# A change to a kernel

A Trainium2 kernel in raw Bass. Each change is traced through the code before it is run; then its result is given, and at the end why.

## The inputs

From the reference program:

~~~python
kernel_name = 'mk_seq_preln_d2_jaxref_r8_1499e8'
~~~

The reference program's inputs, by name, type and shape:

~~~text
L0_attn_hidden_states: float32 [4, 1024, 128]
L0_attn_wq: float32 [128, 128]
L0_attn_bq: float32 [128]
L0_attn_wk: float32 [128, 128]
L0_attn_bk: float32 [128]
L0_attn_wv: float32 [128, 128]
L0_attn_bv: float32 [128]
L0_attn_wo: float32 [128, 128]
L0_attn_bo: float32 [128]
L0_attn_wfq: float32 [128, 128]
L0_attn_bfq: float32 [128]
L0_attn_wfg: float32 [128, 128]
L0_attn_bfg: float32 [128]
L0_attn_up: float32 [16, 1, 8]
L0_attn_uz: float32 [16, 1, 8]
L0_ffn_gate_w: float32 [64, 128]
L0_ffn_gate_b: float32 [64]
L0_ffn_w1: float32 [64, 88, 128]
L0_ffn_w2: float32 [64, 128, 88]
L0_ffn_w3: float32 [64, 88, 128]
L0_ffn_ws1: float32 [176, 128]
L0_ffn_ws2: float32 [128, 176]
L0_ffn_ws3: float32 [176, 128]
L1_attn_ln1_g: float32 [128]
L1_attn_ln1_b: float32 [128]
L1_attn_wq: float32 [128, 128]
L1_attn_wk: float32 [128, 128]
L1_attn_wv: float32 [128, 128]
L1_attn_wo: float32 [128, 128]
L1_attn_bo: float32 [128]
L1_attn_ln2_g: float32 [128]
L1_attn_ln2_b: float32 [128]
L1_attn_w_ff1: float32 [128, 512]
L1_attn_b_ff1: float32 [512]
L1_attn_w_ff2: float32 [512, 128]
L1_attn_b_ff2: float32 [128]
L1_attn_w_d: float32 [128, 128]
L1_attn_b_d: float32 [128]
L1_ffn_router_w: float32 [8, 128]
L1_ffn_gate_w: float32 [8, 128, 256]
L1_ffn_gate_b: float32 [8, 256]
L1_ffn_up_w: float32 [8, 128, 256]
L1_ffn_up_b: float32 [8, 256]
L1_ffn_down_w: float32 [8, 256, 128]
L1_ffn_down_b: float32 [8, 128]
~~~

## The kernel

This version passes the check below. Parts that the changes do not touch are left out, as marked.

~~~python
from contextlib import ExitStack, contextmanager
import concourse.bass as bass
from concourse import mybir
F32 = mybir.dt.float32
F32R = mybir.dt.float32r
BF16 = mybir.dt.bfloat16
I32 = mybir.dt.int32
U32 = mybir.dt.uint32
ALU = mybir.AluOpType
ACT = mybir.ActivationFunctionType
X_AXIS = mybir.AxisListType.X
P = 128
D = 128
B, S = 4, 1024
NT = B * S // P
TB = S // P
H0, DH0 = 16, 8
GH = 4
NG = H0 // GH
R = 32
EPS = 1e-5
START = 1
E1, F1 = 8, 256
LS = 2
TPS = (2 * B * S // LS - E1) // P + E1
SLOT = D + 2
# ... lines 27 to 33 left out
    def __init__(self, eng, sem, base=0, alone=False):
        self.eng, self.sem, self.base, self.alone, self.n = eng, sem, base, alone, 0
    def done(self, ins):
        ins.then_inc(self.sem, 1)
        self.n += 1
    def settle(self):
        self.eng.wait_ge(self.sem, self.base + self.n)
        if self.alone:
            stand_alone(self.eng)
    def do(self, ins):
        self.done(ins)
        self.settle()
def project_batches(nc, t, sem, ps):
    ctx = ExitStack()
    with ctx:
        def sb(name, shape, dt=F32):
            return ctx.enter_context(nc.sbuf_tensor(name, shape, dt))
# ... lines 51 to 55 left out
        stats = sb("stats", [P, NT, 6])
        mv = sb("mv", [P, NT, 2])
        rstd = sb("rstd", [P, NT])
# ... lines 59 to 62 left out
        cT = sb("cT", [P, S])
# ... lines 64 to 69 left out
        X, qkv, gco, tp = t["X"], t["qkv"], t["gco"], t["tp"]
# ... lines 71 to 73 left out
        st_own, init, fin, rst, trd, turned, xts = (sem("p1_" + n) for n in (
            "stat_steps", "dve_first_steps", "coefficients", "rstd_ready", "xn_ready", "xn_turned", "xn_copied"))
# ... lines 76 to 79 left out
        block = ctx.enter_context(nc.Block())
        STAT_STEPS, FIN_STEPS = TB + 2, 6
# ... lines 82 to 181 left out
            def turned_rows(b):
                for c in range(2):
                    a.wait_ge(turned, 2 * b + c + 1)
                    a.activation(xT[:, b % 2, c * 512:(c + 1) * 512], tp[:, c * 512:(c + 1) * 512],
                                 ACT.Copy).then_inc(xts, 1)
# ... lines 187 to 207 left out
            def turn(b):
                for i in range(TB):
                    if i % (TB // 2) == 0:
                        e.wait_ge(trd, 2 * b + i // (TB // 2) + 1)
                    last = e.transpose(tp[:, i * P:(i + 1) * P], xn[:, b % 2, i, :], t["ident_sb"][:])
                    if i % (TB // 2) == TB // 2 - 1:
                        last.then_inc(turned, 1)
# ... lines 215 to 257 left out
    tmp = scaled[:].rearrange("p t (h d) -> p t h d", h=GH)
# ... lines 259 to 290 left out
    def __init__(self, events, after=None, b=None):
        self.events, self.after = sorted(events, key=lambda x: x[0]), after
# ... lines 293 to 315 left out
def attend(nc, t, sem, ps):
    ctx = ExitStack()
    with ctx:
        def sb(name, shape, dt=F32):
            return ctx.enter_context(nc.sbuf_tensor(name, shape, dt))
        STEPS = 16
# ... lines 322 to 330 left out
        mx, rowmax = sb("mx", [P, GH, TB, 2]), sb("rowmax", [P, GH, TB])
# ... lines 332 to 335 left out
        att = t["att"]
        qrow, krow, vaug, zeros = (t[n] for n in ("qrow", "krow", "vaug", "zeros"))
        pool_own = t["rows_steps"]
# ... lines 339 to 344 left out
        block = ctx.enter_context(nc.Block())
# ... lines 346 to 361 left out
        ALL, EARLY, LATE = range(STEPS), range(LEAD), range(LEAD, STEPS)
        FIRST = [(-40 + 0.1 * i, "QQKK"[i], 0, i % 2) for i in range(4)] + maxima(0, ALL)\
# ... lines 364 to 391 left out
        for r in (first_ring, batch0, ring_of(1, False, False)):
            assert all(x[1] == "X" for x in r.events[-Ring.BANKS:])
        def batches(eng, body):
            body(0, True, False)
            with eng.Fori(1, B - 1) as b:
                body(b, False, False)
            body(B - 1, False, True)
        @block.sync
# ... lines 400 to 405 stand in the diff
            assert PADS * PAD_ROWS * P == SLOT_ROWS and PADS == 2 * B * NG and SLOT_ROWS >= LS * SET_ROWS
            pads = t["pads"][:].rearrange("p n d -> p (n d)")
            def pad(n):
                sp.dma_start(slots[:, bass.ds(n * (PAD_ROWS * SLOT), PAD_ROWS * SLOT)], pads)\
                    .then_inc(zeroed, 16)
            W = zeros.shape[1]
# ... lines 412 to 442 left out
        def _(e):
            def event(b, ring, n):
# ... lines 445 to 447 left out
                bank = tp[ring.bank(n)]
# ... lines 449 to 477 left out
                else:
                    e.wait_ge(pool_own, (b * NG + u + 1) * POOL_STEPS)
                    src = {"Q": qrow, "K": krow}[kind]
# ... lines 481 to 485 left out
            def score_step(b, n, first):
                g, hf, kt, pair = n // 32, n // 16 % 2, n // 2 % 8, n % 2
# ... lines 488 to 537 left out
        def _(a):
            def operands(b, ring, n):
# ... lines 540 to 542 left out
                if kind == "M":
                    if ring.after is not None and (ring is not batch0 or u >= 2):
                        a.wait_ge(m_in, (b * NG + u - 1) * 16 * GH)
                    a.activation(mT[u % 2][:], bank[0:GH * 2 * TB, 0:P], ACT.Copy).then_inc(m_copied, 1)
                else:
                    dst = {"Q": qT, "K": kT}[kind][u % NG]
                    a.activation(dst[:, c * 512:(c + 1) * 512], bank[:], ACT.Copy).then_inc(qk_copied, 1)
            def context(b, u):
                a.wait_ge(pv_done, b * BS + 8 * (u + 1))
                a.activation(ctxT[u % 2][:], ctxp[:], ACT.Copy).then_inc(half_copied, 1)
            def body(b, first, last):
# ... lines 554 to 573 left out
        def _(dve):
# ... lines 575 to 583 left out
            def event(b, ring, n):
                _, kind, u, at = ring.events[n]
                bank = tp[ring.bank(n)]
                if kind == "C":
                    dve.wait_ge(tp_full, ring.full(n))
                    v = bank[:].rearrange("p (i h r) -> p i h r", i=4, h=GH)
                    dve.reciprocal(rden[:, u % 2], v[:, :, :, DH0]).then_inc(dve_c, 1)
                    dve.wait_ge(dve_c, b * 2 * NG + u + 1)
                    g, hf = u // 2 % NG, u % 2
                    tiles = bass.ds(b * TB + (4 * hf if u >= 0 else -4), 4)
                    o = att[:, tiles, g * R:(g + 1) * R].rearrange("p i (h d) -> p i h d", h=GH)
                    dve.tensor_tensor(o, v[:, :, :, 0:DH0],
                                      rden[:, u % 2].unsqueeze(3).broadcast_to([P, 4, GH, DH0]),
                                      ALU.mult).then_inc(tp_free, 1)
                elif kind == "X":
                    dve.wait_ge(tp_full, ring.full(n))
                    h, i, c = at
                    dve.reduce_max(mx[:, h, i, c:c + 1], bank[:], X_AXIS).then_inc(tp_free, 1)
                    if at == LAST_ROWS:
                        row_maxima(b, u, ring, n)
            def body(b, first, last):
                ring = ring_of(b, first, last)
                for n in range(len(ring.events)):
                    event(b, ring, n)
# ... lines 608 to 610 left out
CH = 4
NC = NT // CH
E0, K0, CAP, I0 = 64, 6, 64, 88
SI = 2 * I0
ROW = 2 * D
N_TOK = B * S
def chunks(eng, body):
    body(0, 0, True, False)
    with eng.Fori(0, NC // 2 - 1) as c2:
        for i in range(2):
            body(2 * c2 + 1 + i, (1 + i) % 2, False, False)
    body(NC - 1, 1, False, True)
def normalise_chunk(dve, out, src, mv, c):
    for k in range(CH):
        tile = c * CH + k
        last = dve.tensor_scalar(out[:, k, :], src[:, tile, :], mv[:, 0, bass.ds(tile, 1)],
                                 mv[:, 1, bass.ds(tile, 1)], ALU.subtract, ALU.mult)
    return last
def finish_stats(dve, s, stats, mv, tmp, n):
    s.done(dve.tensor_tensor(mv[:, 0, :], stats[:, :, 1], stats[:, :, 4], ALU.add))
    s.done(dve.tensor_tensor(tmp[:, 0, :], stats[:, :, 1], stats[:, :, 4], ALU.subtract))
    s.do(dve.tensor_tensor(tmp[:, 1, :], stats[:, :, 2], stats[:, :, 5], ALU.add))
    s.done(dve.tensor_scalar(mv[:, 0, :], mv[:, 0, :], 0.5, None, ALU.mult))
    s.done(dve.tensor_scalar(tmp[:, 1, :], tmp[:, 1, :], 1.0 / D, EPS, ALU.mult, ALU.add))
    s.do(dve.scalar_tensor_tensor(out=tmp[:, 0, :], in0=tmp[:, 0, :], scalar=0.25, in1=tmp[:, 0, :],
# ... lines 636 to 744 stand in the diff
        sel, rep, mask = sb("sel", [P, CH, E0]), sb("rep", [P, CH, E0]), sb("mask", [P, CH, E0])
        top = sb("top", [P, CH, 8])
        keyrow = sb("keyrow", [P, CH, E0])
# ... lines 748 to 884 stand in the diff
                for k in range(CH):
                    s.done(dve.max(top[:, k, :], sel[:, k, :]))
                s.settle()
# ... lines 888 to 942 stand in the diff
        def sb(name, shape, dt=F32):
            return ctx.enter_context(nc.sbuf_tensor(name, shape, dt))
        half = N_TOK // 2
        work = sb("work", [P, half])
        first = sb("firstk", [P, CAP])
        both = sb("bothk", [E0, 2 * CAP])
        both2 = sb("bothk2", [E0, 2 * CAP])
        found = sb("found", [E0, CAP])
        keys, slotv = t["keys"], t["slotv"]
        own, turned = sem("p5_dve_steps"), sem("p5_turned")
        block = ctx.enter_context(nc.Block())
        @block.sync
        def _(sp):
            for g in range(WB5):
                t["w5"]["load_up"](sp, g)
                t["w5"]["load_down"](sp, g)
# ... lines 959 to 965 stand in the diff
            t["w7"]["do_split"](pool)
        @block.vector
        def _(dve):
            s = Steps(dve, own)
# ... lines 970 to 979 left out
            dve.wait_ge(turned, 1)
# ... lines 981 to 988 left out
        def _(e):
            e.wait_ge(own, t["pick_steps"] - 5)
            e.transpose(ps[0][0:CAP, 0:E0], found[:], t["ident"][0:E0, 0:E0]).then_inc(turned, 1)
# ... lines 992 to 994 left out
def pick_weights(t, sb, sem):
    w = {"up": sb("w1b", [P, WB5, 2, EG5 * I0]), "down": sb("w2b", [I0, WB5, EG5 * D])}
    w["up_in"], w["down_in"] = ([sem(f"p6_{n}_weights_{i}") for i in range(WB5)] for n in ("up", "down"))
# ... lines 998 to 1006 left out
def routed_experts(nc, t, sem, ps):
    ctx = ExitStack()
    with ctx:
        def sb(name, shape, dt=F32):
            return ctx.enter_context(nc.sbuf_tensor(name, shape, dt))
        GT, EG = GT5, EG5
        NGR = E0 // EG
# ... lines 1014 to 1018 left out
        silu, hid = sb("silu5", [I0, 2, GT * P]), sb("hid5", [I0, 2, GT * P])
        sr = sb("scorerank", [P, NGR, GT, 2])
        dst, dsti = sb("dstf", [P, NGR * GT]), sb("dsti", [P, NGR * GT], I32)
        gth = [sem(f"p6_rows_in_{i}") for i in range(AHEAD)]
        sct = [sem(f"p6_rows_out_{i}") for i in range(YB)]
        turned, turned_sb, up, sil, hrd, down, own, yrd = (sem("p6_" + n) for n in (
            "turned", "turned_copied", "up_done", "silu_done", "hidden_ready", "down_done", "dve_steps",
            "y_ready"))
        block = ctx.enter_context(nc.Block())
        DVE_STEPS = EG + 4
# ... lines 1029 to 1031 left out
        def _(sp):
            for s in t["spent5"]:
                sp.sem_clear(s)
            for g in range(WB5, NGR):
                sp.wait_ge(up, g - WB5 + 1)
                t["w5"]["load_up"](sp, g)
                sp.wait_ge(down, g - WB5 + 1)
                t["w5"]["load_down"](sp, g)
        @block.gpsimd
        def _(pool):
# ... lines 1042 to 1047 left out
            def scatter(g):
                pool.wait_ge(own, (g + 1) * DVE_STEPS)
# ... lines 1050 to 1067 left out
            def turn(g):
                e.wait_ge(gth[g % AHEAD], came(g))
                if g >= 2:
                    e.wait_ge(turned_sb, g - 1)
                for k in range(GT):
                    last = e.transpose(ps[g % 2][:, k * P:(k + 1) * P], xg[:, g % AHEAD, k, 0:D], t["ident"][:])
                last.then_inc(turned, 1)
# ... lines 1075 to 1105 left out
            def turned_rows(g):
                a.wait_ge(turned, g + 1)
                a.activation(xT[:, g % 2, :], ps[g % 2][:], ACT.Copy).then_inc(turned_sb, 1)
# ... lines 1109 to 1155 left out
FF = 4 * D
KSCALE = DH1 ** -0.25
def expert_weights(nc, t, sb, sem):
    NF = F1 // P
# ... lines 1160 to 1162 left out
    w["down"] = sb("down7", [P, E1 * NF * D])
    w["loaded"], w["split_high"], w["split"] = (sem("w7_" + n) for n in ("loaded", "high_parts", "low_parts"))
# ... lines 1165 to 1185 left out
    shapes = {"wk": [P, D], "wqv": [P, 2 * D], "wo": [P, D], "bo": [P, D], "block32": [P, D], "ln": [P, 2]}
    w = {n: sb("l1_" + n, shape) for n, shape in shapes.items()}
    w["loaded"] = sem("p8_loaded")
# ... lines 1189 to 1195 left out
    ctx = ExitStack()
    with ctx:
        def sb(name, shape, dt=F32):
            return ctx.enter_context(nc.sbuf_tensor(name, shape, dt))
# ... lines 1200 to 1202 left out
        wk, wqv, wo, bo, lncol, block32, ld8 = (t["w8"][n] for n in ("wk", "wqv", "wo", "bo", "ln", "block32",
                                                                     "loaded"))
        LOADED = 16 * len(t["w8"]["transfers"])
# ... lines 1206 to 1215 left out
        stats, stats2 = sb("stats7", [P, NT, 6]), sb("stats8", [P, NT, 6])
        vrec = sb("vrec", [P, CH])
        ms, rv = sb("mean_var", [P, NT, 2]), sb("rdev", [P, 2, NT])
        X, XO, mr = t["X"], t["XO"], t["mr"]
        ld = [sem(f"p7_rows_loaded_{i}") for i in range(YB)]
        summed, xs, stat, own, rst, xo_r, h_r, biased = (sem("p7_" + n) for n in (
            "summed", "x_added", "stats", "dve_steps", "rstd_ready", "xo_normed", "h_normed", "xo_biased"))
        stat2, own2, rst2, q_own, k_own, added = (sem("p8_" + n) for n in (
            "stats", "stat_steps", "rstd_ready", "q_steps", "k_steps", "added"))
        turned, kmm, qvm, q_turned, e_turned, ctx_done, applied, projected = (sem("p8_" + n) for n in (
            "turned", "k_done", "qv_done", "q_turned", "exp_k_turned", "context_done", "applied",
            "projected"))
# ... lines 1228 to 1230 left out
        block = ctx.enter_context(nc.Block())
        Q_STEPS, K_STEPS, DEV_STEPS, MEAN_STEPS = 5, 4, CH + 3, TB + 1
        y = t["ybuf"].rearrange("(c k p s) d -> c p k (s d)", k=CH, p=P, s=K0)
        tiles = lambda c: slice(c * CH, (c + 1) * CH)
# ... lines 1235 to 1238 left out
        def _(sp):
            for c in range(NC):
                if c >= YB:
                    sp.wait_ge(summed, c - YB + 1)
                sp.dma_start(yk[:, c % YB, :, :], y[c]).then_inc(ld[c % YB], 16)
            for s in t["spent6"]:
                sp.sem_clear(s)
# ... lines 1246 to 1258 left out
                    pool.tensor_tensor(v, v, t["neg_half"][:, 0:2 * CH].rearrange("p (a k) -> p a k", a=2),
                                       ALU.pow).then_inc(rst, 1)
# ... lines 1261 to 1264 left out
                    pool.tensor_tensor(v, v, t["neg_half"][:, 0:TB], ALU.pow).then_inc(rst2, 1)
# ... lines 1266 to 1277 left out
            def turn(c):
                e.wait_ge(h_r, c + 1)
                if c >= 2:
                    e.wait_ge(q_copied, c - 1)
                for k in range(CH):
                    last = e.transpose(ps[4][:, k * P:(k + 1) * P], h[:, c % 2, k, :], t["ident"][:])
                last.then_inc(turned, 1)
# ... lines 1285 to 1313 left out
            def context(b):
                e.wait_ge(e_copied, b + 1)
                e.wait_ge(v_copied, (b + 1) * CB)
                for k in range(TB):
                    last = e.matmul(ps[5][:, 0:D], ktok[:, k, :], vtok[:, b % 2, k, :], start=(k == 0),
                                    stop=(k == TB - 1))
                last.then_inc(ctx_done, 1)
# ... lines 1321 to 1426 left out
            def normalise(c):
                dve.wait_ge(rst, c + 1)
                for k in range(CH):
                    tile = c * CH + k
                    last = dve.tensor_scalar(XO[:, tile, :], X[:, tile, :], ms[:, tile, 0:1],
                                             rv[:, 0, tile:tile + 1], ALU.subtract, ALU.mult)
                last.then_inc(xo_r, 1)
# ... lines 1434 to 1463 left out
            def context(b):
                s = Steps(dve, k_own, b * K_STEPS + 2)
                dve.wait_ge(ctx_done, b + 1)
                s.do(dve.reciprocal(krec[:], ksum[:]))
                s.done(dve.scalar_tensor_tensor(out=cmat[:], in0=ps[5][:, 0:D], scalar=krec[:],
                                                in1=block32[:], op0=ALU.mult, op1=ALU.mult))
# ... lines 1470 to 1505 left out
def feed_forward_weights(t, sb, sem):
    NF = FF // P
    shapes = {"wf1": [P, FF], "wf2": [P, NF, D], "wd": [P, D], "ln": [P, 2], "bf1": [P, NF], "bf2": [P, 1],
              "bd": [P, D]}
    w = {n: sb("ff_" + n, shape) for n, shape in shapes.items()}
    w["loaded"] = sem("p9_loaded")
# ... lines 1512 to 1518 left out
    shapes = {"rw": [P, E1], "before": [P, P], "ones": [P, P], "slot0": [P, CH * E1], "tok2": [P, NT],
              "tilenum": [P, TPS], "fills": [P, NT], "biases": [P, BROW * E1 // P]}
    w = {n: sb("moe_" + n, shape) for n, shape in shapes.items()}
    w["loaded"] = sem("p10_loaded")
# ... lines 1523 to 1528 left out
def feed_and_experts(nc, t, sem, ps):
    ctx = ExitStack()
    with ctx:
        def sb(name, shape, dt=F32):
            return ctx.enter_context(nc.sbuf_tensor(name, shape, dt))
        NF = FF // P
        W = 2 * F1
        RB, XB, YB = 4, 4, 8
# ... lines 1537 to 1540 left out
        LOADED = 16 * len(t["w9"]["transfers"])
        rw, before, ones, slot0, tok2, tilenum, fills, biases, ld10 = (t["w10"][n] for n in (
            "rw", "before", "ones", "slot0", "tok2", "tilenum", "fills", "biases", "loaded"))
        LOADED10 = 16 * len(t["w10"]["transfers"])
        w_high, w_low, w_down = (t["w7"][n] for n in ("high", "low", "down"))
        X, XO, mr = t["X"], t["XO"], t["mr"]
# ... lines 1547 to 1551 left out
        stats = sb("stats9", [P, NT, 6])
        rows = sb("slotrows", [P, RB, CH, SLOT])
        xfT = sb("xf7T", [P, CH * P])
        lg, mask, key = (sb(n, [P, NT, E1]) for n in ("lg7", "mask7", "key7"))
# ... lines 1556 to 1560 left out
        count, tiles, upto = sb("count7", [P, E1]), sb("tiles7", [P, E1]), sb("upto7", [P, E1])
# ... lines 1562 to 1568 left out
        mx, ex, den, pw = sb("mx7", [P, NT]), sb("ex7", [P, NT, E1]), sb("den7", [P, NT]), sb("pw7", [P, 2, NT])
        xg = sb("xg7", [P, XB, SLOT])
        xh, xl = sb("xh7", [P, 2, P], F32R), sb("xl7", [P, 2, P], F32R)
        sil, hid, hidT = (sb(n, [P, 2, F1]) for n in ("sil7", "hid7", "hidT7"))
        yo, dest = sb("yo7", [P, YB, D]), sb("dest7", [P, 2 * YB], I32)
        nrm, turned, hts, f1, gl, xoturned, xots, d1, xs, stat, own, rst, xb_r = (
            sem("p9_" + n) for n in (
                "normed", "turned", "turned_copied", "ff1_done", "gelu_done", "xo_turned", "xo_copied",
                "product_done", "x_added", "stats", "dve_steps", "rstd_ready", "x_biased"))
# ... lines 1578 to 1588 left out
        xturned, xhs, xls, up, sl, hd, hturned, hTs, dn, yo_r, dest_r = (sem("p11_" + n) for n in (
            "turned", "high", "low", "up_done", "silu_done", "hidden_ready", "hidden_turned", "hidden_copied",
            "down_done", "y_ready", "dest_ready"))
        yld = [sem(f"p12_pairs_in_{i}") for i in range(4)]
        first_r, both_r, st = (sem("p12_" + n) for n in ("first_added", "both_added", "stored"))
        block = ctx.enter_context(nc.Block())
# ... lines 1595 to 1653 left out
            def rstd(c):
                v = mr[:, c * CH:(c + 1) * CH, 1]
                pool.wait_ge(own, (c + 1) * MEAN_STEPS)
                pool.tensor_tensor(v, v, t["neg_half"][:, 0:CH], ALU.pow).then_inc(rst, 1)
# ... lines 1658 to 1691 left out
            def turn(c):
                e.wait_ge(nrm, c + 1)
                if c:
                    e.wait_ge(hts, c)
                for k in range(CH):
                    last = e.transpose(ps[0][:, k * P:(k + 1) * P], h[:, c % 2, k, :], t["ident"][:])
                last.then_inc(turned, 1)
# ... lines 1699 to 1894 left out
            def turned_rows(c):
                a.wait_ge(turned, c + 1)
                if c >= 2:
                    a.wait_ge(f1, (c - 1) * NF)
                a.activation(hT[:, c % 2, :], ps[0][:], ACT.Identity, bias=lncol[:, 1:2],
                             scale=lncol[:, 0:1]).then_inc(hts, 1)
# ... lines 1901 to 1905 left out
            def hidden(c):
                if c >= 2:
                    a.wait_ge(d1, c - 1)
                for n in range(NF):
                    a.wait_ge(f1, c * NF + n + 1)
                    a.activation(f[:, c % 2, n, :], ps[1 + n][:], ACT.Gelu_apprx_tanh,
                                 bias=bf1[:, n:n + 1]).then_inc(gl, 1)
# ... lines 1913 to 1964 left out
        def _(dve):
# ... lines 1966 to 2105 left out
            def hidden(n):
                dve.wait_ge(sl, n + 1)
                if n >= 2:
                    dve.wait_ge(hturned, n - 1)
                dve.tensor_tensor(hid[:, n % 2, :], sil[:, n % 2, :], ps[2 + n % 2][:, F1:2 * F1], ALU.mult)\
                    .then_inc(hd, 1)
# ... lines 2112 to 2116 left out
            def add_pairs(c):
                dve.wait_ge(wown, 16)
                dve.wait_ge(yld[c % 4], 16 * (c // 4 + 1))
                for a, done in ((0, first_r), (1, both_r)):
                    for k in range(CH):
# ... lines 2122 to 2124 left out
                        dve.scalar_tensor_tensor(out=X[:, tile, :], in0=yk[:, c % 4, k, a * D:(a + 1) * D],
                                                 scalar=pw[:, a, tile:tile + 1], in1=X[:, tile, :],
                                                 op0=ALU.mult, op1=ALU.add).then_inc(done, 1)
# ... lines 2128 to 2177 left out
def network(nc, t):
    with ExitStack() as ctx:
        def sb(name, shape, dt=F32, c=ctx):
            return c.enter_context(nc.sbuf_tensor(name, shape, dt))
        def sem(name):
            return ctx.enter_context(nc.semaphore(name))
        @contextmanager
        def passing():
            with ExitStack() as c:
                made = []
                def new(name):
                    made.append(c.enter_context(nc.semaphore(name)))
                    return made[-1]
                yield new, made
        psum = ctx.enter_context(nc.psum_tensor("psum", [P, 4096], F32))
        ps = [psum[:, i * 512:(i + 1) * 512] for i in range(8)]
# ... lines 2194 to 2197 left out
        ident = sb("ident", [P, P])
        t["X"] = sb("X", [P, NT, D])
        t["mv"], t["mr"] = sb("mv_all", [P, 2, NT]), sb("mean_rstd", [P, NT, 2])
        t["neg_half"] = sb("neg_half", [P, NT])
        t["rows_steps"] = sem("rows_built")
        t["stat_sem"], t["keys_in"] = sem("p3_stats"), sem("p4_keys_in")
# ... lines 2204 to 2209 stand in the diff
            with ExitStack() as c2:
                t["gco"] = sb("gco", [P, NT, 2, H0], F32, c2)
                attention_buffers(t, lambda n, shape, dt=F32: sb(n, shape, dt, c2), sem)
                with passing() as (own_sem, t["spent1"]):
                    project_batches(nc, t, own_sem, ps)
# ... lines 2215 to 2221 stand in the diff
            linear_weights, feed_forward_weights, router_weights))
        with ExitStack() as c:
            t["w7"]["raw"] = sb("gateup7", [P, E1, 2, F1], F32, c)
# ... lines 2225 to 2236 stand in the diff
            combine_and_attend(nc, t, own_sem, ps)
        feed_and_experts(nc, t, sem, ps)
def constants(np):
    u = np.arange(S, dtype=np.float64) - S // 2
    u2_low = np.mod(u * u, 128)
# ... lines 2242 to 2244 left out
    return {
# ... lines 2246 to 2251 left out
        "slot0": np.broadcast_to(np.tile(N_TOK // LS * np.arange(E1) + 1, CH), (P, CH * E1)).astype(np.float32),
# ... lines 2253 to 2257 left out
def kernel(**inputs):
# ... lines 2259 to 2291 left out
    t["rows"] = nc.dram_tensor("token_rows", (N_TOK, ROW), F32, kind="Internal").ap()
# ... lines 2293 to 2298 left out
~~~

## The check

Each version is built for the chip and then run in the instruction-level simulator with its race detector on. The run must end, and the outputs must be finite and agree with the reference within bounds. A version can fail by a data race, a semaphore race, a deadlock, NaN or inf, wrong values, a read of memory that it has not written, or a refusal by the build. The simulator fills memory that was never written with NaN and refuses most reads of bytes that still belong to an earlier tile.

## Change 1, to the kernel above

~~~diff
--- before.py
+++ after.py
@@ -400,6 +400,7 @@
         def _(sp):
             for s in t["spent1"]:
                 sp.sem_clear(s)
+            load_weights(sp, t["w4"])
             rows = t["ybuf"].rearrange("(p n) d -> p (n d)", p=P)
             slots = t["slots"].rearrange("(p n) d -> p (n d)", p=P)
             PADS = SLOT_ROWS // P // PAD_ROWS
@@ -636,109 +637,31 @@
                                   op0=ALU.mult, op1=ALU.mult))
     s.do(dve.tensor_tensor(mv[:, 1, :], tmp[:, 0, :], tmp[:, 1, :], ALU.add))
 STATS_STEPS = 7
-def output_projection(nc, t, sem, ps):
+def load_weights(sp, w):
+    for dst, src in w["transfers"]:
+        sp.dma_start(dst, src).then_inc(w["loaded"], 16)
+def gate_weights(t, sb, sem):
+    shapes = {"gw": [P, E0], "gb": [P, E0], "ws1": [P, SI], "ws3": [P, SI], "ws2": [I0, 2, D], "tokv": [P, NT],
+              "wo": [P, D], "bo": [P, D]}
+    w = {n: sb(n + "4", shape) for n, shape in shapes.items()}
+    w["loaded"] = sem("p4_loaded")
+    w["transfers"] = [(w["wo"][:], t["wo"]), (w["bo"][:], t["bo"].partition_broadcast(P)),
+                      (w["gw"][:], t["gate_wT"]), (w["ws1"][:], t["ws1T"]), (w["ws3"][:], t["ws3T"]),
+                      (w["ws2"][:], t["ws2T"]), (w["tokv"][:], t["tokv"]),
+                      (w["gb"][:], t["gate_b0"].partition_broadcast(P))]
+    return w
+def project_and_gate(nc, t, sem, ps):
     ctx = ExitStack()
     with ctx:
         def sb(name, shape, dt=F32):
             return ctx.enter_context(nc.sbuf_tensor(name, shape, dt))
-        wo, bo = sb("wo0", [P, D]), sb("bo0", [P, D])
-        ctile = sb("ctile", [P, 2, CH, D])
+        gw, gb, ws1, ws3, ws2, tokv, wo, bo, loaded = (t["w4"][n] for n in (
+            "gw", "gb", "ws1", "ws3", "ws2", "tokv", "wo", "bo", "loaded"))
+        LOADED = 16 * len(t["w4"]["transfers"])
+        XR = 3
         cT = sb("ctxTt", [P, 2, CH * P])
-        stats, tmp = sb("stats3", [P, NT, 6]), sb("tmp3", [P, 2, NT])
-        X, att, mv = t["X"], t["att"], t["mv"]
-        loaded, biased, taken, turned, turned_sb, proj, added, own, varr = (sem("p3_" + n) for n in (
-            "loaded", "x_biased", "ctx_taken", "turned", "turned_copied", "projected", "added",
-            "dve_steps", "var_ready"))
-        block = ctx.enter_context(nc.Block())
-        @block.sync
-        def _(sp):
-            for s in t["spent2"]:
-                sp.sem_clear(s)
-            for counter in (turned, added):
-                sp.sem_inc(counter, START)
-            sp.dma_start(wo[:], t["wo"]).then_inc(loaded, 16)
-            sp.dma_start(bo[:], t["bo"].partition_broadcast(P)).then_inc(loaded, 16)
-            load_weights(sp, t["w4"])
-        @block.gpsimd
-        def _(pool):
-            pool.wait_ge(loaded, 32)
-            with pool.Fori(0, NC) as c:
-                pool.tensor_tensor(X[:, bass.ds(c * CH, CH), :], X[:, bass.ds(c * CH, CH), :],
-                                   bo[:].unsqueeze(1).broadcast_to([P, CH, D]), ALU.add).then_inc(biased, 1)
-            pool.wait_ge(own, STATS_STEPS)
-            pool.tensor_tensor(mv[:, 1, :], mv[:, 1, :], t["neg_half"][:, 0:NT], ALU.pow).then_inc(varr, 1)
-            pool.wait_ge(varr, 1)
-        @block.scalar
-        def _(a):
-            def take(c, i):
-                a.activation(ctile[:, i, :, :], att[:, bass.ds(c * CH, CH), :], ACT.Copy).then_inc(taken, 1)
-            def body(c, i, first, last):
-                if not last:
-                    a.wait_ge(turned, START + c)
-                    take(c + 1, 1 - i)
-                a.wait_ge(turned, START + c + 1)
-                a.activation(cT[:, i, :], ps[i][:], ACT.Copy).then_inc(turned_sb, 1)
-            take(0, 0)
-            chunks(a, body)
-        @block.tensor
-        def _(e):
-            e.wait_ge(loaded, 32)
-            def turn(c, i):
-                e.wait_ge(taken, c + 1)
-                for k in range(CH):
-                    last = e.transpose(ps[i][:, k * P:(k + 1) * P], ctile[:, i, k, :], t["ident"][:])
-                last.then_inc(turned, 1)
-            def body(c, i, first, last_chunk):
-                if not last_chunk:
-                    turn(c + 1, 1 - i)
-                e.wait_ge(turned_sb, c + 1)
-                if not first:
-                    e.wait_ge(added, START + c - 1)
-                for k in range(CH):
-                    last = e.matmul(ps[2 + i][:, k * D:(k + 1) * D], cT[:, i, k * P:(k + 1) * P], wo[:],
-                                    start=True, stop=True)
-                last.then_inc(proj, 1)
-            turn(0, 0)
-            chunks(e, body)
-        @block.vector
-        def _(dve):
-            def statistics(c):
-                for k in range(CH):
-                    dve.bn_stats(stats[:, c * CH + k, :], X[:, c * CH + k, :]).then_inc(t["stat_sem"], 1)
-            def body(c, i, first, last):
-                dve.wait_ge(proj, c + 1)
-                dve.wait_ge(biased, c + 1)
-                xc = X[:, bass.ds(c * CH, CH), :]
-                dve.tensor_tensor(xc, xc, ps[2 + i][:].rearrange("p (k d) -> p k d", k=CH),
-                                  ALU.add).then_inc(added, 1)
-                if not first:
-                    dve.wait_ge(added, START + c)
-                    statistics(c - 1)
-            chunks(dve, body)
-            dve.wait_ge(added, START + NC)
-            statistics(NC - 1)
-            dve.wait_ge(t["stat_sem"], NT)
-            finish_stats(dve, Steps(dve, own), stats, mv, tmp, NT)
-def load_weights(sp, w):
-    for dst, src in w["transfers"]:
-        sp.dma_start(dst, src).then_inc(w["loaded"], 16)
-def gate_weights(t, sb, sem):
-    shapes = {"gw": [P, E0], "gb": [P, E0], "ws1": [P, SI], "ws3": [P, SI], "ws2": [I0, 2, D], "tokv": [P, NT]}
-    w = {n: sb(n, shape) for n, shape in shapes.items()}
-    w["loaded"] = sem("p4_loaded")
-    w["transfers"] = [(w["gw"][:], t["gate_wT"]), (w["ws1"][:], t["ws1T"]), (w["ws3"][:], t["ws3T"]),
-                      (w["ws2"][:], t["ws2T"]), (w["tokv"][:], t["tokv"]),
-                      (w["gb"][:], t["gate_b0"].partition_broadcast(P))]
-    return w
-def gate_and_shared(nc, t, sem, ps):
-    ctx = ExitStack()
-    with ctx:
-        def sb(name, shape, dt=F32):
-            return ctx.enter_context(nc.sbuf_tensor(name, shape, dt))
-        gw, gb, ws1, ws3, ws2, tokv, loaded = (t["w4"][n] for n in ("gw", "gb", "ws1", "ws3", "ws2", "tokv",
-                                                                    "loaded"))
-        LOADED = 16 * len(t["w4"]["transfers"])
-        xrow = sb("xrow", [P, 2, CH, ROW])
+        stats = sb("stats3", [P, NT, 6])
+        xrow = sb("xrow", [P, XR, CH, ROW])
         xnT = sb("xnT", [P, 2, CH * P])
         mx, den = sb("gmx", [P, 2, CH]), sb("gden", [P, 2, CH])
         sc = sb("gsc", [P, CH, E0])
@@ -748,137 +671,231 @@
         zero = sb("gzero", [P, E0])
         silu = sb("silu", [I0, 2 * CH * P])
         hid = sb("hid", [I0, 2, 2 * CH * P])
-        X, mv, keys = t["X"], t["mv"], t["keys"]
-        (pool_own, norm, turned, turned_sb, up, sil, hrd, down, gat, ex, own, kt, stored, ysum) = (
+        X, att, mr, keys = t["X"], t["att"], t["mr"], t["keys"]
+        (biased, ctx_turned, ctx_copied, proj, added, st_own, rst) = (sem("p4_" + n) for n in (
+            "x_biased", "ctx_turned", "ctx_copied", "projected", "proj_added", "stat_steps", "rstd_ready"))
+        (pool_own, norm, turned, turned_sb, up, sil, hrd, down, gat, ex, own, kt, keys_in, ysum) = (
             sem("p4_" + n) for n in ("pool_steps", "x_normed", "turned", "turned_copied", "up_done", "silu_done",
                                      "hidden_ready", "down_done", "gate_done", "exp_done", "dve_steps",
-                                     "keys_turned", "rows_stored", "z_added"))
+                                     "keys_turned", "keys_copied", "z_added"))
+        stored = [sem(f"p4_rows_stored_{i}") for i in range(XR)]
         block = ctx.enter_context(nc.Block())
         rows = t["rows"].rearrange("(c k p) r -> c p k r", k=CH, p=P)
-        DVE_STEPS, POOL_CHUNK = 6 + 3 * CH, 3
+        DVE_STEPS, POOL_CHUNK, STAT_STEPS = 6 + 3 * CH, 3, CH + 2
         FIRST = 1
+        def of_chunk(c):
+            return slice(c * CH, (c + 1) * CH)
+        def bc(ap):
+            return ap.unsqueeze(2).broadcast_to([P, CH, E0])
         @block.sync
         def _(sp):
-            for counter in (stored, hrd, ysum, kt, t["keys_in"]):
-                sp.sem_inc(counter, START)
-            for s in t["spent3"]:
+            for s in t["spent2"]:
                 sp.sem_clear(s)
-            with sp.Fori(0, NC // 2) as c2:
-                for i in range(2):
-                    c = 2 * c2 + i
-                    sp.wait_ge(own, FIRST + (c + 1) * DVE_STEPS)
-                    sp.dma_start(rows[c], xrow[:, i, :, :]).then_inc(stored, 16)
-            sp.wait_ge(stored, START + 16 * NC)
+            for c in range(NC):
+                sp.wait_ge(own, FIRST + (c + 1) * DVE_STEPS)
+                sp.dma_start(rows[c], xrow[:, c % XR, :, :]).then_inc(stored[c % XR], 16)
+            for i in range(XR):
+                sp.wait_ge(stored[i], 16 * len(range(i, NC, XR)))
         @block.gpsimd
         def _(pool):
             pool.wait_ge(loaded, LOADED)
-            def bc(ap):
-                return ap.unsqueeze(2).broadcast_to([P, CH, E0])
-            def body(c, i, first, last):
+            def bias(c):
+                xc = X[:, of_chunk(c), :]
+                pool.tensor_tensor(xc, xc, bo[:].unsqueeze(1).broadcast_to([P, CH, D]), ALU.add)\
+                    .then_inc(biased, 1)
+            def rstd(c):
+                pool.wait_ge(st_own, (c + 1) * STAT_STEPS)
+                v = mr[:, of_chunk(c), 1]
+                pool.tensor_tensor(v, v, t["neg_half"][:, 0:CH], ALU.pow).then_inc(rst, 1)
+            for c in range(3):
+                bias(c)
+            for c in range(2):
+                rstd(c)
+            for c in range(NC):
                 s = Steps(pool, pool_own, c * POOL_CHUNK, alone=True)
-                score = xrow[:, i, :, D:D + E0]
+                score = xrow[:, c % XR, :, D:D + E0]
                 pool.wait_ge(own, FIRST + c * DVE_STEPS + 4)
                 stand_alone(pool)
-                s.do(pool.tensor_tensor(score, score, bc(den[:, i, :]), ALU.mult))
+                s.do(pool.tensor_tensor(score, score, bc(den[:, c % 2, :]), ALU.mult))
                 s.do(pool.tensor_tensor(sel[:], score, gb[:].unsqueeze(1).broadcast_to([P, CH, E0]),
                                         ALU.add))
+                if c + 3 < NC:
+                    bias(c + 3)
                 pool.wait_ge(own, FIRST + c * DVE_STEPS + 6 + 2 * CH)
                 stand_alone(pool)
-                if not first:
-                    pool.wait_ge(kt, START + c)
+                if c:
+                    pool.wait_ge(kt, c)
                     stand_alone(pool)
-                s.do(pool.tensor_tensor(keyrow[:], mask[:], bc(tokv[:, bass.ds(c * CH, CH)]), ALU.mult))
+                s.do(pool.tensor_tensor(keyrow[:], mask[:], bc(tokv[:, of_chunk(c)]), ALU.mult))
                 assert s.n == POOL_CHUNK
-            chunks(pool, body)
+                if c + 2 < NC:
+                    rstd(c + 2)
         @block.scalar
         def _(a):
-            def exponentials(c, i):
+            def context(c):
+                a.wait_ge(ctx_turned, c + 1)
+                if c >= 2:
+                    a.wait_ge(proj, c - 1)
+                a.activation(cT[:, c % 2, :], ps[0][:], ACT.Copy).then_inc(ctx_copied, 1)
+            def turned_rows(c):
+                a.wait_ge(turned, c + 1)
+                if c >= 2:
+                    a.wait_ge(up, c - 1)
+                a.activation(xnT[:, c % 2, :], ps[0][:], ACT.Copy).then_inc(turned_sb, 1)
+            def exponentials(c):
                 a.wait_ge(own, FIRST + c * DVE_STEPS + 2)
-                a.activation(xrow[:, i, :, D:D + E0], sc[:], ACT.Exp).then_inc(ex, 1)
-            def body(c, i, first, last):
+                a.activation(xrow[:, c % XR, :, D:D + E0], sc[:], ACT.Exp).then_inc(ex, 1)
+            def key_rows(c):
+                i = c % 2
+                a.wait_ge(kt, c + 1)
+                a.activation(keys[i * E0:(i + 1) * E0, (c // 2) * CH * P:(c // 2 + 1) * CH * P], ps[7][0:E0, :],
+                             ACT.Copy).then_inc(keys_in, 1)
+            context(0)
+            context(1)
+            turned_rows(0)
+            context(2)
+            exponentials(0)
+            for c in range(NC):
                 a.wait_ge(up, c + 1)
-                a.wait_ge(hrd, START + c)
+                if c:
+                    a.wait_ge(hrd, c)
                 a.activation(silu[:], t["bank23"][0:I0, :], ACT.Silu).then_inc(sil, 1)
-                if not last:
-                    exponentials(c + 1, 1 - i)
-            exponentials(0, 0)
-            chunks(a, body)
+                if c + 1 < NC:
+                    turned_rows(c + 1)
+                if c:
+                    key_rows(c - 1)
+                if c + 3 < NC:
+                    context(c + 3)
+                if c + 1 < NC:
+                    exponentials(c + 1)
+            key_rows(NC - 1)
+            a.wait_ge(keys_in, NC)
         @block.tensor
         def _(e):
-            e.wait_ge(loaded, LOADED)
-            def turn(c, i):
+            def turn_context(c):
+                for k in range(CH):
+                    last = e.transpose(ps[0][:, k * P:(k + 1) * P], att[:, c * CH + k, :], t["ident"][:])
+                last.then_inc(ctx_turned, 1)
+            def projection(c):
+                e.wait_ge(ctx_copied, c + 1)
+                for k in range(CH):
+                    last = e.matmul(ps[6][:, k * D:(k + 1) * D], cT[:, c % 2, k * P:(k + 1) * P], wo[:],
+                                    start=True, stop=True)
+                last.then_inc(proj, 1)
+            def turn(c):
                 e.wait_ge(norm, c + 1)
                 for k in range(CH):
-                    last = e.transpose(ps[0][:, k * P:(k + 1) * P], xrow[:, i, k, 0:D], t["ident"][:])
+                    last = e.transpose(ps[0][:, k * P:(k + 1) * P], xrow[:, c % XR, k, 0:D], t["ident"][:])
                 last.then_inc(turned, 1)
-            def gate(c, i, first=False):
+            def gate(c):
                 e.wait_ge(turned_sb, c + 1)
-                if not first:
+                if c:
                     e.wait_ge(own, FIRST + (c - 1) * DVE_STEPS + 2)
                     stand_alone(e)
                 for k in range(CH):
-                    last = e.matmul(ps[1][:, k * E0:(k + 1) * E0], xnT[:, i, k * P:(k + 1) * P], gw[:],
+                    last = e.matmul(ps[1][:, k * E0:(k + 1) * E0], xnT[:, c % 2, k * P:(k + 1) * P], gw[:],
                                     start=True, stop=True)
                 last.then_inc(gat, 1)
             def turn_keys(c):
                 e.wait_ge(pool_own, (c + 1) * POOL_CHUNK)
-                e.wait_ge(t["keys_in"], START + c)
+                if c:
+                    e.wait_ge(keys_in, c)
                 stand_alone(e)
                 for k in range(CH):
                     last = e.transpose(ps[7][0:E0, k * P:(k + 1) * P], keyrow[:, k, :], t["ident"][:])
                 last.then_inc(kt, 1)
-            def down_rows(c, i):
-                e.wait_ge(hrd, START + c + 1)
-                e.wait_ge(ysum, START + c)
+            def down_rows(c):
+                e.wait_ge(hrd, c + 1)
+                if c + 3 < NC:
+                    e.wait_ge(added, c + 4)
+                elif c:
+                    e.wait_ge(ysum, c)
                 for k in range(CH):
                     for f in range(2):
                         last = e.matmul(ps[6][:, k * D:(k + 1) * D],
-                                        hid[:, i, f * CH * P + k * P:f * CH * P + (k + 1) * P],
+                                        hid[:, c % 2, f * CH * P + k * P:f * CH * P + (k + 1) * P],
                                         ws2[:, f, :], start=(f == 0), stop=(f == 1))
                 last.then_inc(down, 1)
-            def body(c, i, first, last_chunk):
+            turn_context(0)
+            e.wait_ge(loaded, LOADED)
+            projection(0)
+            turn_context(1)
+            e.wait_ge(added, 1)
+            projection(1)
+            turn(0)
+            e.wait_ge(turned_sb, 1)
+            turn_context(2)
+            gate(0)
+            for c in range(NC):
                 e.wait_ge(turned_sb, c + 1)
-                e.wait_ge(hrd, START + c)
+                if c:
+                    e.wait_ge(hrd, c)
                 for w, bank in ((ws1, 2), (ws3, 4)):
                     for f in range(2):
-                        last = e.matmul(ps[bank + f][0:I0, :], w[:, f * I0:(f + 1) * I0], xnT[:, i, :],
+                        last = e.matmul(ps[bank + f][0:I0, :], w[:, f * I0:(f + 1) * I0], xnT[:, c % 2, :],
                                         start=True, stop=True)
                 last.then_inc(up, 1)
-                if not last_chunk:
-                    turn(c + 1, 1 - i)
-                if not first:
+                if c + 2 < NC:
+                    if c < 2:
+                        e.wait_ge(added, c + 2)
+                    else:
+                        e.wait_ge(ysum, c - 1)
+                    projection(c + 2)
+                if c + 1 < NC:
+                    turn(c + 1)
+                if c:
                     turn_keys(c - 1)
-                    down_rows(c - 1, 1 - i)
-                if not last_chunk:
-                    gate(c + 1, 1 - i)
-                else:
-                    turn_keys(c)
-                    down_rows(c, i)
-            turn(0, 0)
-            gate(0, 0, first=True)
-            chunks(e, body)
+                    down_rows(c - 1)
+                if c + 3 < NC:
+                    e.wait_ge(turned_sb, c + 2)
+                    turn_context(c + 3)
+                if c + 1 < NC:
+                    gate(c + 1)
+            turn_keys(NC - 1)
+            down_rows(NC - 1)
         @block.vector
         def _(dve):
             Steps(dve, own).do(dve.memset(zero[:], 0.0))
-            def bc(ap):
-                return ap.unsqueeze(2).broadcast_to([P, CH, E0])
-            def normalise(c, i):
-                normalise_chunk(dve, xrow[:, i, :, 0:D], X, mv, c).then_inc(norm, 1)
-            def turned_rows(c, i):
-                dve.wait_ge(turned, c + 1)
-                dve.tensor_copy(xnT[:, i, :], ps[0][:]).then_inc(turned_sb, 1)
-            def logits(c, i):
+            def add_projection(c):
+                dve.wait_ge(proj, c + 1)
+                dve.wait_ge(biased, c + 1)
+                xc = X[:, of_chunk(c), :]
+                dve.tensor_tensor(xc, xc, ps[6][:].rearrange("p (k d) -> p k d", k=CH),
+                                  ALU.add).then_inc(added, 1)
+            def statistics(c):
+                s = Steps(dve, st_own, c * STAT_STEPS, alone=True)
+                dve.wait_ge(added, c + 1)
+                tiles = range(c * CH, (c + 1) * CH)
+                for i in tiles:
+                    s.done(dve.bn_stats(stats[:, i, :], X[:, i, :]))
+                s.settle()
+                for i in tiles:
+                    last = dve.bn_aggr(mr[:, i, :], stats[:, i, :])
+                s.do(last)
+                v = mr[:, of_chunk(c), 1]
+                s.done(dve.tensor_scalar(v, v, EPS, None, ALU.add))
+                assert s.n == STAT_STEPS
+            def normalise(c):
+                dve.wait_ge(rst, c + 1)
+                if c >= XR:
+                    dve.wait_ge(stored[c % XR], 16 * (c // XR))
+                for k in range(CH):
+                    i = c * CH + k
+                    last = dve.tensor_scalar(xrow[:, c % XR, k, 0:D], X[:, i, :], mr[:, i, 0:1], mr[:, i, 1:2],
+                                             ALU.subtract, ALU.mult)
+                last.then_inc(norm, 1)
+            def logits(c):
                 s = Steps(dve, own, FIRST + c * DVE_STEPS, alone=True)
                 dve.wait_ge(gat, c + 1)
                 g = ps[1][:, 0:CH * E0].rearrange("p (k e) -> p k e", k=CH)
-                s.do(dve.reduce_max(mx[:, i, :], g, X_AXIS))
-                s.do(dve.tensor_tensor(sc[:], g, bc(mx[:, i, :]), ALU.subtract))
-            def sums(c, i):
+                s.do(dve.reduce_max(mx[:, c % 2, :], g, X_AXIS))
+                s.do(dve.tensor_tensor(sc[:], g, bc(mx[:, c % 2, :]), ALU.subtract))
+            def sums(c):
                 s = Steps(dve, own, FIRST + c * DVE_STEPS + 2, alone=True)
                 dve.wait_ge(ex, c + 1)
-                s.do(dve.reduce_sum(den[:, i, :], xrow[:, i, :, D:D + E0], X_AXIS))
-                s.done(dve.reciprocal(den[:, i, :], den[:, i, :]))
-            def picks(c, i):
+                s.do(dve.reduce_sum(den[:, c % 2, :], xrow[:, c % XR, :, D:D + E0], X_AXIS))
+                s.done(dve.reciprocal(den[:, c % 2, :], den[:, c % 2, :]))
+            def picks(c):
                 s = Steps(dve, own, FIRST + c * DVE_STEPS + 4, alone=True)
                 dve.wait_ge(pool_own, c * POOL_CHUNK + 2)
                 stand_alone(dve)
@@ -888,55 +905,53 @@
                 s.do(dve.memset(top[:, :, K0:8], 3.0e38))
                 for k in range(CH):
                     s.done(dve.match_replace(rep[:, k, :], top[:, k, :], sel[:, k, :], -3.0e38))
-            def masks(c, first):
+            def masks(c):
                 s = Steps(dve, own, FIRST + c * DVE_STEPS + 5 + 2 * CH, alone=True)
                 s.settle()
-                if not first:
+                if c:
                     dve.wait_ge(pool_own, c * POOL_CHUNK)
                     stand_alone(dve)
                 s.done(dve.tensor_tensor(mask[:], rep[:], sel[:], ALU.not_equal))
-            def ranks(c, i):
+            def ranks(c):
                 s = Steps(dve, own, FIRST + c * DVE_STEPS + 6 + 2 * CH, alone=True)
                 s.settle()
                 for k in range(CH):
-                    s.done(dve.tensor_tensor_scan(xrow[:, i, k, D + E0:ROW], mask[:, k, :], zero[:],
+                    s.done(dve.tensor_tensor_scan(xrow[:, c % XR, k, D + E0:ROW], mask[:, k, :], zero[:],
                                                   0.0, ALU.add, ALU.add))
                 assert 6 + 2 * CH + s.n == DVE_STEPS
-            def hidden(c, i):
+            def hidden(c):
                 dve.wait_ge(sil, c + 1)
-                dve.tensor_tensor(hid[:, i, :], silu[:], t["bank45"][0:I0, :], ALU.mult).then_inc(hrd, 1)
-            def finish(c, i):
-                dve.wait_ge(kt, START + c + 1)
-                dve.tensor_copy(keys[i * E0:(i + 1) * E0, bass.ds((c - i) * (CH * P // 2), CH * P)],
-                                ps[7][0:E0, :]).then_inc(t["keys_in"], 1)
+                if c >= 2:
+                    dve.wait_ge(down, c - 1)
+                dve.tensor_tensor(hid[:, c % 2, :], silu[:], t["bank45"][0:I0, :], ALU.mult).then_inc(hrd, 1)
+            def finish(c):
                 dve.wait_ge(down, c + 1)
-                xc = X[:, bass.ds(c * CH, CH), :]
+                xc = X[:, of_chunk(c), :]
                 dve.tensor_tensor(xc, xc, ps[6][:].rearrange("p (k d) -> p k d", k=CH),
                                   ALU.add).then_inc(ysum, 1)
-            def body(c, i, first, last):
-                sums(c, i)
-                if not last:
-                    if not first:
-                        dve.wait_ge(stored, START + 16 * c)
-                    normalise(c + 1, 1 - i)
-                picks(c, i)
-                if not last:
-                    turned_rows(c + 1, 1 - i)
-                masks(c, first)
-                hidden(c, i)
-                ranks(c, i)
-                if not last:
-                    logits(c + 1, 1 - i)
-                if not first:
-                    finish(c - 1, 1 - i)
-                if last:
-                    finish(c, i)
-            normalise(0, 0)
             dve.wait_ge(loaded, LOADED)
-            turned_rows(0, 0)
-            logits(0, 0)
-            chunks(dve, body)
-            dve.wait_ge(t["keys_in"], START + NC)
+            for c in range(2):
+                add_projection(c)
+                statistics(c)
+            normalise(0)
+            logits(0)
+            for c in range(NC):
+                sums(c)
+                if c + 1 < NC:
+                    normalise(c + 1)
+                picks(c)
+                if c + 2 < NC:
+                    add_projection(c + 2)
+                masks(c)
+                hidden(c)
+                ranks(c)
+                if c + 2 < NC:
+                    statistics(c + 2)
+                if c + 1 < NC:
+                    logits(c + 1)
+                if c:
+                    finish(c - 1)
+            finish(NC - 1)
 def pick_slots(nc, t, sem, ps):
     ctx = ExitStack()
     with ctx:
@@ -959,7 +974,7 @@
             t["w7"]["load"](sp)
             for w in ("w8", "w9", "w10"):
                 load_weights(sp, t[w])
-            for s in t["spent4"]:
+            for s in t["spent3"]:
                 sp.sem_clear(s)
         @block.gpsimd
         def _(pool):
@@ -2204,6 +2219,7 @@
         t["ident_dram"], t["ident_sb"] = t["ident"], ident
         t["ident"] = ident
         t["w4"] = gate_weights(t, sb, sem)
+        t["keys"] = sb("keys", [P, N_TOK // 2])
         with ExitStack() as c:
             t["qkv"] = sb("qkv", [P, NT, 3 * D], F32, c)
             t["att"] = t["qkv"][:, :, 0:D]
@@ -2215,7 +2231,7 @@
                 with passing() as (own_sem, t["spent2"]):
                     attend(nc, t, own_sem, ps)
             with passing() as (own_sem, t["spent3"]):
-                output_projection(nc, t, own_sem, ps)
+                project_and_gate(nc, t, own_sem, ps)
         t["XO"] = sb("XO", [P, NT, D])
         t["w7"] = expert_weights(nc, t, sb, sem)
         t["w8"], t["w9"], t["w10"] = (weights(t, sb, sem) for weights in (
@@ -2225,12 +2241,8 @@
             for n, dt in (("slotv", F32), ("tok", F32), ("full", F32), ("gidx", I32)):
                 t[n] = sb(n, [P, E0 // 2], dt, c)
             t["w5"] = pick_weights(t, lambda n, shape: sb(n, shape, F32, c), sem)
-            with ExitStack() as c2:
-                t["keys"] = sb("keys", [P, N_TOK // 2], F32, c2)
-                with passing() as (own_sem, t["spent4"]):
-                    gate_and_shared(nc, t, own_sem, ps)
-                with passing() as (own_sem, t["spent5"]):
-                    pick_slots(nc, t, own_sem, ps)
+            with passing() as (own_sem, t["spent5"]):
+                pick_slots(nc, t, own_sem, ps)
             with passing() as (own_sem, t["spent6"]):
                 routed_experts(nc, t, own_sem, ps)
         with passing() as (own_sem, t["spent7"]):
~~~

### Trace

1. Hunks in order.
 - attend's SP queue gains `load_weights(sp, t["w4"])` after the spent1 clears.
 - `output_projection` and `gate_and_shared` become `project_and_gate`. It unrolls NC=8 chunks. Bank 0 is shared by context and xn transposes, bank 6 by projection and down; bank 1 is logits, 2-5 up, 7 keys. `xrow` has 3 slots, `stored` is a list of 3, `mr` replaces `mv`, and key and xn copies move to ScalarE.
 - w4 gains wo and bo (8 transfers).
 - pick_slots clears spent3 instead of spent4.
 - `keys` moves to network level; spent4 disappears.

2. Weights. `w["loaded"]` is made by the outer `sem`, so no spent list clears it. LOADED = 16*8 = 128. Pool, TensorE and VectorE each wait 128 before using wo, bo, gw, gb, tokv, ws*. Only the full total is waited on, so no partial count is trusted. The destinations are network-level tensors. `turn_context(0)` precedes the wait but reads only `att` and `ident`. Closed.

3. Bank 0: can a transpose overwrite an uncopied one? PE order is tc0, proj0 (`ctx_copied`≥1), tc1, proj1 (≥2), turn0, `turned_sb`≥1, tc2. In the loop:
 - c=0: proj2 waits ctx_copied 3, so tc2 is copied before turn(1); `turned_sb`≥2 precedes tc3.
 - c=3: proj5 waits 6 (tc5 was issued at c=2), then turn(4), then turned_sb 5, then tc6.
 - c=5: proj7 waits 8 before turn(6).
 - c=6: no projection, but the previous writer is turn(6), and the top wait `turned_sb, c+1` = 7 covers it.
 
 ScalarE takes context0, context1, rows0, context2, then rows(c+1), context(c+3), the same order. Closed.

4. Bank 6: projection and down interleave.
 - c=0: proj2 waits added 2.
 - c=1: proj3 waits added 3; down(0) waits `added, c + 4` = 4, which is proj3's add.
 - c=2: proj4 waits ysum 1 (finish(0)); down(1) waits added 5.
 - c=5: proj7 waits ysum 4 (down(3) drained); down(4) waits added 8.
 - c=6: down(5) takes the `elif`, ysum 5; c=7: down(6), ysum 6; the tail down(7), ysum 7.
 
 Every PE write follows VectorE's read. The Trainium skill states that unsynchronised engines on one bank and quadrant collide; here none are. Each start=True group finishes before the next opens.

5. Banks 1-5 and 7. gate(c) waits own FIRST+(c-1)*18+2, the end of logits(c-1). up(c) waits hrd c, which follows hidden(c-1) reading banks 4-5 and, through sil, silu's read of 2-3. turn_keys(c) waits keys_in c, so key_rows(c-1) has left bank 7. Closed.

6. SBUF reuse.
 - cT: context(c) waits proj c-1, the reader two chunks back.
 - xnT: turned_rows(c) waits up c-1. gate(c-2) also reads that slot, but it is issued before up(c-2), and the skill says MATMULs complete in program order.
 - hid: hidden(c) waits down c-1.
 - silu: ScalarE waits hrd c.
 - sc: logits(c+1) follows `ex`≥c+1 in sums(c).
 - keyrow: Pool waits kt c. mask: VectorE waits pool_own 3c.
 - sel: Pool's own wait at +4 of chunk c follows masks(c-1).
 
 Closed.

7. xrow and the stores. normalise(3) waits stored[0]≥16, normalise(5) stored[2]≥16, normalise(6) stored[0]≥32. ScalarE's exp into the same slot follows own from logits, after that normalise on VectorE. Could two stores share one semaphore in flight? Store c+3 waits own from VectorE work after normalise(c+3), which waited for store c. Final totals are 48, 48, 32 for chunks {0,3,6}, {1,4,7}, {2,5}. Closed.

8. Counts. sums ends at +4; picks adds 4 max, 1 memset, 4 replaces to 13; masks 14; ranks 18 = 6+3*4. Statistics: 4 bn_stats + 1 + 1 = 6 = CH+2. Pool adds 3 per chunk. rstd(c) waits 6(c+1), which includes the EPS add.

9. X and mr. Is each same-engine read-after-write held? add_projection waits biased; statistics waits added; bn_stats settles before bn_aggr; `s.do(last)` settles before the EPS add; normalise waits rst. The skill says VectorE is a strict FIFO, and its DRAIN keeps the next operation from starting until the pipe empties, but that same page warns that DRAIN does not make a read-after-write safe. The semaphore on the last of four bn_aggr covers the other three, since they come before it on the same strict FIFO.

10. Deadlock, middle trip c=3.
 - PE: up(3) needs hrd 3 (trip 2); proj5 needs ysum 2 (finish(1), VectorE trip 2); turn(4) needs norm 5; keys(2); down(2) needs added 6; tc6; gate(4).
 - VectorE: sums(3) needs exp(3), ScalarE trip 2; normalise(4) needs rst 5, Pool trip 2 after statistics(4), VectorE trip 2; picks(3); add 5 needs proj5, early in PE trip 3; hidden(3) needs silu(3); statistics(5); logits(4) needs gate(4); finish(2) needs down(2).
 - ScalarE: silu(3), rows(4), key_rows(2), context(6), exp(4), each after the matching PE step.
 - Pool: trip 2 keyrow needs kt 2, issued in PE trip 2; trip 3's rstd(5) follows statistics(5).
 
 No cycle. Prologue: normalise(0) needs rstd(0), issued after three biases; PE's turn(0) waits for it, and nothing VectorE needs for it comes after turn(0). The last trip drops every c+1 step, and the tails serve chunk 7. Closed.

11. keys. Old column (c-i)*256 and new (c//2)*512 agree: c=5, i=1 gives 1024 both ways. ScalarE reads PSUM partitions 0-63 and writes SBUF 64-127; ScalarE may read PSUM and write SBUF, and VectorE's old copy used the same partition shift. ScalarE ends with `a.wait_ge(keys_in, NC)`. Lines of pick_slots that read keys are left out; whether they touch t["keys_in"] or t["mv"] is not shown.

12. Names, clears and space. "p4_keys_copied" avoids the still-made "p4_keys_in"; suffixed weights ("wo4") are distinct from "l1_wo". spent2 is cleared in the new block and spent3 in pick_slots, matching the renumbering; `stored` is made by the passing `sem`, so it is in the list. keys (8192 B) and wo, bo (1024 B) now live through attention and all later phases. Those totals cannot be formed, since buffer lines are left out. project_and_gate itself runs with qkv (49152 B) but without gco, attention buffers or w7.

13. Weighing. No fault appears. The riskiest access is the projection/down sharing of bank 6, closed by `e.wait_ge(added, c + 4)` and `e.wait_ge(ysum, c - 1)`. What remains is unseen SBUF room and hidden users of old names. The forecast is that the version passes.

Verdict before the run: it passes the check (chance of passing: 82 in 100).

### Result

The version passed the check. It also gave the right result on a Trainium2 chip.

## Why change 1 passed

A near version failed with a semaphore race:

~~~text
SemaphoreRace: DVE (I-12065) waits for semaphore $162 p4_rows_stored >= 16, which can be met by SP (I-11256) (incremented it to 16) and also by SP (I-11258) (incremented it to 32): on hardware the wait may pass after either.
~~~

From that version to this one:

~~~diff
--- before.py
+++ after.py
@@ -675,8 +675,9 @@
         (biased, ctx_turned, ctx_copied, proj, added, st_own, rst) = (sem("p4_" + n) for n in (
             "x_biased", "ctx_turned", "ctx_copied", "projected", "proj_added", "stat_steps", "rstd_ready"))
-        (pool_own, norm, turned, turned_sb, up, sil, hrd, down, gat, ex, own, kt, keys_in, stored, ysum) = (
+        (pool_own, norm, turned, turned_sb, up, sil, hrd, down, gat, ex, own, kt, keys_in, ysum) = (
             sem("p4_" + n) for n in ("pool_steps", "x_normed", "turned", "turned_copied", "up_done", "silu_done",
                                      "hidden_ready", "down_done", "gate_done", "exp_done", "dve_steps",
-                                     "keys_turned", "keys_copied", "rows_stored", "z_added"))
+                                     "keys_turned", "keys_copied", "z_added"))
+        stored = [sem(f"p4_rows_stored_{i}") for i in range(XR)]
         block = ctx.enter_context(nc.Block())
         rows = t["rows"].rearrange("(c k p) r -> c p k r", k=CH, p=P)
@@ -693,6 +694,7 @@
             for c in range(NC):
                 sp.wait_ge(own, FIRST + (c + 1) * DVE_STEPS)
-                sp.dma_start(rows[c], xrow[:, c % XR, :, :]).then_inc(stored, 16)
-            sp.wait_ge(stored, 16 * NC)
+                sp.dma_start(rows[c], xrow[:, c % XR, :, :]).then_inc(stored[c % XR], 16)
+            for i in range(XR):
+                sp.wait_ge(stored[i], 16 * len(range(i, NC, XR)))
         @block.gpsimd
         def _(pool):
@@ -877,5 +879,5 @@
                 dve.wait_ge(rst, c + 1)
                 if c >= XR:
-                    dve.wait_ge(stored, 16 * (c - XR + 1))
+                    dve.wait_ge(stored[c % XR], 16 * (c // XR))
                 for k in range(CH):
                     i = c * CH + k
~~~

The riskiest place is the reuse of `xrow`, now three slots deep, while row stores are in flight. `normalise(c)` overwrites slot `c % XR`, so it must know that the store of chunk c-3 has landed.

The passing version gives each slot its own semaphore: `.then_inc(stored[c % XR], 16)` and `dve.wait_ge(stored[c % XR], 16 * (c // XR))`. normalise(3) waits `stored[0]` ≥ 16, normalise(6) waits ≥ 32. Store 3 is issued only after VectorE has finished chunk 3, hence after normalise(3) passed its wait on store 0, so two stores never share a semaphore in flight.

The near version had one `stored` and waited `16 * (c - XR + 1)`, 16 for c=3. By then the stores of chunks 0 and 1 may be in flight together; the store of chunk 2 is issued only after `ranks(2)`, which follows normalise(3) on VectorE. The message names the wait ≥ 16 and two SP increments, to 16 and to 32, that can each meet it; these are likely the stores of chunks 0 and 1.

The deciding rule comes from the DMA skill page and agrees with the message: completion is not FIFO, and in-flight DMAs sharing a semaphore can fill each other's count, so a wait that counts only some of them can pass early; one semaphore per in-flight slot avoids this. On a chip the shared count could let VectorE overwrite rows still being read; that is not run.

The trace in hindsight. The forecast was right. Step 7 decided it: it asked whether two stores could share one semaphore in flight and closed that with normalise's wait on `stored[c % XR]`; its totals 48, 48, 32 recount correctly. Step 13 ranked bank 6 as riskiest, though the near version's fault lay in the stores.

Step 9 is wrong where it says "bias(c+3) is two chunks ahead of any reader"; in VectorE trip c the reader is add_projection(c+2), one chunk behind bias(c+3). The order holds through `dve.wait_ge(biased, c + 1)`.

Steps 11 and 12 left open the unseen pick_slots lines and the SBUF total; the pass settles that the build finds room and that no unseen name breaks the simulated run, and the chip run gave the right result.

To carry over. When a single or double buffer drained by DMA becomes a deeper ring, check how many stores can be in flight at each wait, and that every store on a wait's semaphore that the wait does not count is ordered after that wait or after the stores it counts; one semaphore per in-flight slot is a simple way to get this.
